# A change to a kernel

A Trainium2 kernel in raw Bass. Each change is traced through the code before it is run; then its result is given, and at the end why.

## The kernel

This version passes the check below. Parts that the changes do not touch are left out, as marked.

~~~python
# ... lines 1 to 3 stand in the diff
F32 = mybir.dt.float32
F32R = mybir.dt.float32r
U32 = mybir.dt.uint32
ALU = mybir.AluOpType
ACT = mybir.ActivationFunctionType
AX_X = mybir.AxisListType.X
P = 128
BANK = 512
LN_EPS = 1e-5
LN_OUT_EPS = 1e-6
RSQRT_MAGIC = 0x5F3759DF
ROW_PAD = 16
TOP = 2
ROWS = 256
class Shapes:
    def __init__(self, x, ctx, w_win, w_router, moe_w1, null_kv, wq1):
        self.B, self.N, self.D = x.shape
        self.M, self.C = ctx.shape[1], ctx.shape[2]
        self.TT = self.N // P
        self.T = self.B * self.TT
        self.DC = self.D // P
        self.CC = self.C // P
        self.H = 16
        self.DH0 = self.D // self.H
        self.KT0 = (self.M + self.N) // P
        self.DH1 = null_kv.shape[1]
        self.I1 = wq1.shape[1]
        self.KT1 = self.M // P
        self.FM = w_win.shape[1]
        self.E = w_router.shape[1]
        self.F = moe_w1.shape[2]
        self.FT = self.F // P
        self.MOST = -(-self.T * P // ROWS)
        self.REGION = self.MOST * ROWS
        self.TILES = TOP * self.T * P // ROWS + self.E - 1
# ... lines 39 to 46 stand in the diff
    def statistics_steps(self, dve, rows, eps):
        nc, n = self.nc, self.tiles
        dve.drain()
        for t in range(n):
            nc.vector.bn_stats(self.stats[:, t, :], rows(t))
        yield
        dve.drain()
# ... lines 54 to 60 stand in the diff
        nc.vector.tensor_scalar(half, var, -0.5, None, ALU.mult)
        dve.drain()
        nc.vector.tensor_scalar(guess.bitcast(U32), tmp.bitcast(U32), -1.0, float(RSQRT_MAGIC), ALU.mult, ALU.add)
        yield
        dve.drain()
        for _ in range(self.STEPS):
            nc.vector.tensor_tensor(tmp, guess, guess, ALU.mult)
            dve.drain()
            nc.vector.tensor_tensor(tmp, tmp, half, ALU.mult)
            dve.drain()
            nc.vector.scalar_tensor_tensor(out=guess, in0=tmp, scalar=1.5, in1=guess, op0=ALU.add, op1=ALU.mult)
# ... lines 72 to 80 stand in the diff
        yield
        dve.drain()
# ... lines 83 to 95 left out
        for _ in range(self.STEPS - 1):
            self.refine(dve)
# ... lines 98 to 112 stand in the diff
        norm.statistics(dve, lambda t: x[:, b * tiles + t, :], LN_EPS)
    for t in range(tiles):
        last = norm.apply(out[:, b * tiles + t, :], x[:, b * tiles + t, :], t)
    return last
class Router:
    def __init__(self, nc, s, sb):
        T, E, D = s.TT, s.E, s.D
        self.nc, self.s = nc, s
        self.w = sb("w", [P, s.DC, E])
        self.b = sb("b", [P, E])
        self.lower = sb("lower", [P, P])
        self.ones = sb("ones", [P, P])
# ... lines 125 to 177 stand in the diff
        dve.drain()
        for k in range(TOP):
# ... lines 180 to 195 left out
    def add_counts(self, dve, c, src):
        T, E = self.s.TT, self.s.E
        for t in range(T):
            dve.drain()
            self.nc.vector.tensor_tensor(self.run[:, c * T + t + 1, :], self.run[:, c * T + t, :],
                                         src[:, (T + t) * E:(T + t + 1) * E], ALU.add)
        dve.drain()
        return self.nc.vector.tensor_tensor(self.work[:], self.run[:, c * T:(c + 1) * T, :],
                                            src[:, 0:T * E].rearrange("p (t e) -> p t e", t=T), ALU.add)
# ... lines 205 to 212 left out
    def count_tiles(self, dve, row, short):
        E, MOST, nc = self.s.E, self.s.MOST, self.nc
# ... lines 215 to 220 left out
        dve.drain()
        nc.vector.reduce_sum(self.n_tiles[:], self.full[:], AX_X)
# ... lines 223 to 243 stand in the diff
                                self.unused[:].unsqueeze(1).to_broadcast([P, n, E]), ALU.mult)
    def list_starts(self, dve, first, n):
        nc, s = self.nc, self.s
        some = slice(first, first + n)
# ... lines 248 to 254 left out
    def end_starts(self, first, n):
        some = slice(first, first + n)
        return self.nc.vector.tensor_scalar(self.start_ids[:, some], self.tile_start[:, some],
                                            float(self.s.E * self.s.REGION), None, ALU.min)
def layer0(nc, s, g, bank, wide, dram):
    T, H, DH, N, D, B = s.TT, s.H, s.DH0, s.N, s.D, s.B
    ST = 64
# ... lines 262 to 271 left out
    MAXES = HQ * T * 2
    MAX_AHEAD = MAXES + 12
# ... lines 274 to 318 left out
    for n, at in enumerate(sorted(slots)):
# ... lines 320 to 328 left out
    for at in sorted(slots):
        if at[0] < 0:
            first_users[fill_bank[slots[at]]] = slots[at]
    with ExitStack() as ctx:
        def sb(name, shape, dt=F32):
            return ctx.enter_context(nc.sbuf_tensor("l0_" + name, shape, dt))
        def sem(name):
            return ctx.enter_context(nc.semaphore("l0_" + name))
# ... lines 337 to 345 left out
        w2 = sb("w2", [P, 8])
# ... lines 347 to 370 left out
        norm = Norm(nc, T, sb("stats", [P, T, 6]), sb("mv", [P, T, 2]), sb("work", [P, 4, T]))
# ... lines 372 to 389 left out
        misc_psum = sem("misc_psum")
# ... lines 391 to 419 left out
        with nc.Block() as block:
# ... lines 421 to 728 left out
            def _(dve):
# ... lines 730 to 872 left out
                for i in range(8):
# ... lines 874 to 879 stand in the diff
    KT = s.KT1
    SCALE = float(DH) ** -0.5
    GROUPS = s.B * PAIRS
# ... lines 883 to 886 left out
    router, scattered = g["router"], g["scattered"]
    rows_out, slot_ids, run = router.rows, router.slot_ids, router.run
    routed = rows_out[1][:, :, 0:D]
    E, WIDE = s.E, D + ROW_PAD
    ROUTED = s.B - 1
# ... lines 892 to 917 left out
    for c in range(ROUTED):
        first = (c + 1) * PAIRS + PAIRS - 1
# ... lines 920 to 929 left out
    with ExitStack() as ctx:
        def sb(name, shape, dt=F32):
# ... lines 932 to 947 stand in the diff
        q_sb = sb("q_sb", [P, 2, N])
        k_sb = sb("k_sb", [P, 2, s.M])
# ... lines 950 to 961 left out
        stats = sb("stats", [P, T, 6])
        mv = sb("mv", [P, T, 2])
# ... lines 964 to 969 stand in the diff
        rT, either, top, weight = router.rT, router.either, router.top, router.weight
# ... lines 971 to 984 left out
        misc_psum = sem("l1_misc_psum")
# ... lines 986 to 996 left out
        out_normed = sem("l1_out_normed")
# ... lines 998 to 1003 stand in the diff
        exped = sem("l1_exped")
# ... lines 1005 to 1014 left out
        def last_fill(*names):
            return fill_no[names] + 1
        with nc.Block() as block:
            @block.sync
            def _(sp):
                def load_context(b):
                    sp.dma_start(ctxT[:], dram["ctxT"][b].rearrange("(c p) n -> p c n", p=P)).then_inc(ctx_ready, 16)
                sp.dma_start(wq[:], dram["wq"].rearrange("(c p) n -> p c n", p=P)).then_inc(wq_loaded, 16)
                load_context(0)
                sp.dma_start(wk[:], dram["wkv"][:, 0:s.I1].rearrange("(c p) n -> p c n", p=P)).then_inc(wk_loaded, 16)
                sp.dma_start(wv[:], dram["wkv"][:, s.I1:2 * s.I1].rearrange("(c p) n -> p c n", p=P)).then_inc(wv_loaded, 16)
                sp.dma_start(wo[:], dram["wo"].rearrange("(c p) n -> p c n", p=P)).then_inc(wo_loaded, 16)
                sp.dma_start(w_router[:], dram["w_router"].rearrange("(c p) n -> p c n", p=P)).then_inc(router_loaded, 16)
                sp.dma_start(b_router[:], dram["b_router"].partition_broadcast(P)).then_inc(router_loaded, 16)
                sp.wait_ge(zeroed, 1)
                clear = g["xs_dram"].rearrange("(n p) d -> p n d", p=P)
                sp.dma_start(clear, zeros[:].unsqueeze(1).to_broadcast([P, clear.shape[1], WIDE])).then_inc(cleared, 16)
                for b in range(1, s.B):
                    sp.wait_ge(misc_psum, last_fill("k", b * PAIRS - 1))
                    load_context(b)
# ... lines 1035 to 1040 stand in the diff
                    n = i * T + t
                    if t == 0:
# ... lines 1043 to 1372 left out
            def _(dve):
# ... lines 1374 to 1381 left out
                def normalize(i, t):
# ... lines 1383 to 1387 left out
                    for j in range(2):
                        part = probs[:, i % 2, t, j, :]
                        last = nc.vector.tensor_scalar(part, part, pair_cols(recip, i, t)[:, j:j + 1], None, ALU.mult)
                    last.then_inc(p_ready, 1)
                def rank_experts():
                    dve.wait_ge(zeroed, 1)
                    router.compare(dve)
# ... lines 1395 to 1408 stand in the diff
                        last = nc.vector.scalar_tensor_tensor(out=x_t, in0=routed[:, t, :], scalar=gates[:, 3:4], in1=x_t,
                                                              op0=ALU.mult, op1=ALU.add)
                    if some[-1] == T - 1:
                        last.then_inc(residual_added, 1)
                def read_fill(at):
# ... lines 1414 to 1416 left out
                    kind, rest = what[0], what[1:]
                    dve.wait_ge(misc_psum, fill_no[what] + 1)
# ... lines 1419 to 1451 left out
                def add_output(b, some):
                    for t in some:
                        dve.wait_ge(bias_added, b * T + t + 1)
                        dve.wait_ge(scaled, b * T + t + 1)
                        nc.vector.tensor_tensor(tokens(b)[:, t, :], tokens(b)[:, t, :], rows[:, t, :], ALU.add)
# ... lines 1457 to 1487 left out
                def extra(b, p, r):
# ... lines 1489 to 1525 left out
                    if b >= 2:
# ... lines 1527 to 1537 left out
                        if at == (4, 1):
                            dve.wait_ge(scattered, 16 * TOP * T * c)
                            router.choose_slots(dve).then_inc(slots_ready, 1)
                    if b + 1 == s.B:
# ... lines 1542 to 1546 left out
                        if at == (6, 2):
                            dve.wait_ge(scattered, 16 * TOP * T * c)
                            router.choose_slots(dve).then_inc(slots_ready, 1)
                        if at == (6, 3):
                            dve.wait_ge(exped, c + 1)
                            router.weigh_tops(dve).then_inc(weights_ready, 1)
# ... lines 1553 to 1566 stand in the diff
                    pass
                norm_tokens(0, range(T))
                for i in range(-3, GROUPS):
                    for r in range(4):
# ... lines 1571 to 1576 left out
                            normalize(i + 1, r)
# ... lines 1578 to 1583 stand in the diff
    NB = T // TB
# ... lines 1585 to 1592 stand in the diff
    WIDE = D + ROW_PAD
    xs_dram = g["xs_dram"]
    OUT_ROWS = T * P
    out_rows = out.rearrange("b n d -> (b n) d")
    with ExitStack() as ctx:
        def sb(name, shape, dt=F32):
            return ctx.enter_context(nc.sbuf_tensor("moe_" + name, shape, dt))
        def sem(name):
# ... lines 1601 to 1616 stand in the diff
        rT_dve = sem("moe_rT_dve")
# ... lines 1618 to 1623 stand in the diff
        slots_ready = sem("moe_slots_ready")
# ... lines 1625 to 1627 left out
        w13_hi = sb("w13_hi", [P, SPLITS, 2 * s.DC, P], F32R)
# ... lines 1629 to 1643 stand in the diff
        w2_split = sem("moe_w2_split")
        xsT_psum = sem("moe_xsT_psum")
        xs_rounded = sem("moe_xs_rounded")
        xsT_ready = sem("moe_xsT_ready")
        places_ready = sem("moe_places_ready")
# ... lines 1649 to 1657 left out
        STEPS = TILES * FT
        LAST_B = NB - 1
        FIRST = s.FIRST
        CHAIN = {"rT": 10, "logits": 12, "counts": 17, "exp": 17, "scale": 21, "scatter": 22}
        last_tokens = g["x"][:, LAST_B * TB:(LAST_B + 1) * TB, :]
# ... lines 1663 to 1666 left out
        def tile_stored(queue, i):
            queue.wait_ge(y_stored[i % 2], 16 * HALVES * (i // 2 + 1))
        PIECES = STEPS // PIECE
        def hid(k):
            return up_bank(k)[:, ROWS:2 * ROWS]
        def arrived(k):
            return (k // PIECE) % W_SLOTS, slice(k % PIECE * P, (k % PIECE + 1) * P), k % PIECE
# ... lines 1674 to 1699 stand in the diff
                            sp.wait_ge(tiles_ready, 1)
# ... lines 1701 to 1712 stand in the diff
                sp.wait_ge(base_stored, 16 * NB)
# ... lines 1714 to 1716 left out
            def _(pe):
                def transposes(i):
# ... lines 1719 to 1724 stand in the diff
                                                       xs[:, i % 2, h, c * P:(c + 1) * P], g["ident"][:])
                    last.then_inc(xsT_psum, 1)
                def up(k):
                    i, f = divmod(k, FT)
                    pe.wait_ge(w13_split, k + 1)
# ... lines 1730 to 1738 left out
                def down(k):
                    i, f = divmod(k, FT)
# ... lines 1741 to 1746 stand in the diff
                    hi, lo = w2_hi[:, k % SPLITS, :], w2_lo[:, k % SPLITS, :]
# ... lines 1748 to 1755 left out
                def route_last(k):
# ... lines 1757 to 1763 left out
                    if k == CHAIN["logits"]:
# ... lines 1765 to 1769 left out
                                                        router.w[:, c, :], start=(c == 0), stop=(c == s.DC - 1))
# ... lines 1771 to 1779 stand in the diff
                    i, f = divmod(k, FT)
                    if k < STEPS:
                        if f == 0:
                            pe.wait_ge(xsT_ready, i + 1)
# ... lines 1784 to 1790 left out
            def _(act):
                def round_weights(k):
                    slot_k, cols, row = arrived(k)
                    if k % PIECE == 0:
                        act.wait_ge(w_ready[slot_k], 48 * (k // PIECE // W_SLOTS + 1))
                    nc.scalar.activation(w2_hi[:, k % SPLITS, :], w2[:, slot_k, row, :], ACT.Copy).then_inc(w2_rounded, 1)
                    nc.scalar.activation(w13_hi[:, k % SPLITS], w13[:, slot_k, :, cols], ACT.Copy).then_inc(w13_rounded, 1)
# ... lines 1798 to 1833 left out
            def _(dve):
                def split_down(k):
                    slot_k, _, row = arrived(k)
                    dve.wait_ge(w2_rounded, k + 1)
                    nc.vector.tensor_tensor(w2_lo[:, k % SPLITS, :], w2[:, slot_k, row, :],
                                            w2_hi[:, k % SPLITS, :].bitcast(F32), ALU.subtract).then_inc(w2_split, 1)
                def split_rows(i):
                    dve.wait_ge(xs_rounded, i + 1)
                    nc.vector.tensor_tensor(xs_lo[:, i % 2], bank(7).rearrange("p (c n) -> p c n", c=s.DC),
                                            xs_hi[:, i % 2].bitcast(F32), ALU.subtract).then_inc(xsT_ready, 1)
                    if i >= 3:
                        tile_stored(dve, i - 3)
                    nc.vector.tensor_scalar(places[:, i % 3, :], xs[:, i % 2, :, D], float(OUT_ROWS), None,
                                            ALU.add).then_inc(places_ready, 1)
                def evacuate_y(i):
# ... lines 1849 to 1851 left out
                    nc.vector.tensor_scalar(y_sb[:, i % 2].rearrange("p h d -> p (h d)"), y_bank(i), g["gates"][:, 3:4], None,
# ... lines 1853 to 1862 stand in the diff
                                                              scalar=g["gates"][:, 3:4], in1=last_tokens[:, t, :],
# ... lines 1864 to 1868 left out
                                                ALU.mult).then_inc(scaled_dve, 1)
# ... lines 1870 to 1878 stand in the diff
                    some = slice(FIRST, TILES)
# ... lines 1880 to 1883 left out
                first, second = range(0, TB // 2), range(TB // 2, TB)
                statistics = norm.fine_steps(dve, lambda t: last_tokens[:, t, :], LN_EPS)
# ... lines 1886 to 1894 stand in the diff
                        dve.drain()
# ... lines 1896 to 1912 left out
                    if k == 16:
# ... lines 1914 to 1920 stand in the diff
                    if k == 20:
# ... lines 1922 to 1936 left out
                    if k == 29:
                        router.list_starts(dve, FIRST, TILES - FIRST)
                        add_first_used()
                        router.end_starts(FIRST, TILES - FIRST).then_inc(tiles_ready, 1)
                    if k == 32:
# ... lines 1942 to 1957 stand in the diff
                    i, f = divmod(k, FT)
# ... lines 1959 to 1961 left out
                    if k >= 1:
                        dve.wait_ge(hid_rounded, k)
                        nc.vector.tensor_tensor(hid_lo[:, (k - 1) % 3, :], hid(k - 1),
                                                hid_hi[:, (k - 1) % 3, :].bitcast(F32), ALU.subtract).then_inc(hid_ready, 1)
# ... lines 1966 to 1974 left out
            def _(pool):
                def split_up(k):
                    slot_k, cols, _ = arrived(k)
                    pool.wait_ge(w13_rounded, k + 1)
                    nc.gpsimd.tensor_tensor(w13_lo[:, k % SPLITS], w13[:, slot_k, :, cols],
                                            w13_hi[:, k % SPLITS].bitcast(F32), ALU.subtract).then_inc(w13_split, 1)
                def scatter_rows(k, t):
                    nc.gpsimd.indirect_dma_start(
                        out=xs_dram, out_offset=bass.IndirectOffsetOnAxis(ap=slot_ids[:, k, t:t + 1], axis=0),
                        in_=router.rows[k][:, t, :], in_offset=None).then_inc(scattered, 16)
# ... lines 1985 to 2007 left out
                pool.wait_ge(scattered, 16 * TOP * TB * LAST_B)
# ... lines 2009 to 2020 left out
def flamingo(nc, dram, out):
    s = Shapes(dram["x"], dram["ctx"], dram["w_in"], dram["w_router"], dram["moe_w1"], dram["null_kv"], dram["wq"])
    with ExitStack() as ctx:
        def sb(name, shape, dt=F32):
            return ctx.enter_context(nc.sbuf_tensor(name, shape, dt))
        psum = ctx.enter_context(nc.psum_tensor("psum", [P, 8 * BANK], F32))
        def bank(i):
            return psum[:, i * BANK:(i + 1) * BANK]
# ... lines 2029 to 2032 left out
        g["router"] = Router(nc, s, lambda name, shape, dt=F32: sb("router_" + name, shape, dt))
# ... lines 2034 to 2042 stand in the diff
    import numpy as np
# ... lines 2044 to 2059 left out
    dram = {k[3:]: nc.dram_tensor(k, v.shape, mybir.dt.from_np(v.dtype), kind="ExternalInput").ap()
# ... lines 2061 to 2065 left out
~~~

## The check

Each version is built for the chip and then run in the instruction-level simulator with its race detector on. The run must end, and the outputs must be finite and agree with the reference within bounds. A version can fail by a data race, a semaphore race, a deadlock, NaN or inf, wrong values, a read of memory that it has not written, or a refusal by the build. The simulator fills memory that was never written with NaN and refuses most reads of bytes that still belong to an earlier tile.

## Change 1, to the kernel above

~~~diff
--- before.py
+++ after.py
@@ -1,3 +1,4 @@
+import math
 from contextlib import ExitStack
 import concourse.bass as bass
 from concourse import mybir
@@ -39,8 +40,9 @@
         self.FIRST = -(-(TOP * (self.T - self.TT) * P - self.E * (ROWS - 1)) // ROWS)
 class Norm:
     STEPS = 3
-    def __init__(self, nc, tiles, stats, mv, work):
+    def __init__(self, nc, tiles, stats, mv, work, guess=None):
         self.nc, self.tiles, self.stats, self.mv, self.work = nc, tiles, stats, mv, work
+        self.guess = work[:, 1, 0:tiles] if guess is None else guess
     def statistics(self, dve, rows, eps):
         for _ in self.statistics_steps(dve, rows, eps):
             pass
@@ -54,7 +56,8 @@
         for t in range(n):
             nc.vector.bn_aggr(self.mv[:, t, :], self.stats[:, t, :])
         dve.drain()
-        var, guess, half, tmp = (self.work[:, i, 0:n] for i in range(4))
+        var, half, tmp = (self.work[:, i, 0:n] for i in (0, 2, 3))
+        guess = self.guess
         nc.vector.tensor_scalar(var, self.mv[:, 0:n, 1], 1.0, eps, ALU.mult, ALU.add)
         dve.drain()
         nc.vector.tensor_scalar(tmp.bitcast(U32), var.bitcast(U32), 1, None, ALU.logical_shift_right)
@@ -72,9 +75,29 @@
             dve.drain()
         self.rstd = guess
         yield
+    def after_stats(self, dve, eps):
+        nc, n = self.nc, self.tiles
+        var, half, tmp = (self.work[:, i, 0:n] for i in (0, 2, 3))
+        guess = self.guess
+        dve.drain()
+        for t in range(n):
+            nc.vector.bn_aggr(self.mv[:, t, :], self.stats[:, t, :])
+        dve.drain()
+        nc.vector.tensor_scalar(var, self.mv[:, 0:n, 1], 1.0, eps, ALU.mult, ALU.add)
+        dve.drain()
+        nc.vector.tensor_scalar(tmp.bitcast(U32), var.bitcast(U32), 1, None, ALU.logical_shift_right)
+        nc.vector.tensor_scalar(half, var, -0.5, None, ALU.mult)
+        dve.drain()
+        nc.vector.tensor_scalar(guess.bitcast(U32), tmp.bitcast(U32), -1.0, float(RSQRT_MAGIC), ALU.mult, ALU.add)
+        yield
+        dve.drain()
+        for _ in range(self.STEPS):
+            self.refine(dve)
+        yield
     def fine_steps(self, dve, rows, eps):
         nc, n = self.nc, self.tiles
-        var, guess, half, tmp = (self.work[:, i, 0:n] for i in range(4))
+        var, half, tmp = (self.work[:, i, 0:n] for i in (0, 2, 3))
+        guess = self.guess
         dve.drain()
         for t in range(n):
             nc.vector.bn_stats(self.stats[:, t, :], rows(t))
@@ -98,15 +121,15 @@
         yield
     def refine(self, dve):
         nc, n = self.nc, self.tiles
-        _, guess, half, tmp = (self.work[:, i, 0:n] for i in range(4))
-        nc.vector.tensor_tensor(tmp, guess, guess, ALU.mult)
-        dve.drain()
-        nc.vector.tensor_tensor(tmp, tmp, half, ALU.mult)
+        guess, half, tmp = self.guess, self.work[:, 2, 0:n], self.work[:, 3, 0:n]
+        nc.vector.tensor_tensor(tmp, half, guess, ALU.mult)
+        dve.drain()
+        nc.vector.tensor_tensor(tmp, tmp, guess, ALU.mult)
         dve.drain()
         nc.vector.scalar_tensor_tensor(out=guess, in0=tmp, scalar=1.5, in1=guess, op0=ALU.add, op1=ALU.mult)
         dve.drain()
     def apply(self, out, row, t):
-        return self.nc.vector.tensor_scalar(out, row, self.mv[:, t, 0:1], self.work[:, 1, t:t + 1],
+        return self.nc.vector.tensor_scalar(out, row, self.mv[:, t, 0:1], self.guess[:, t:t + 1],
                                             ALU.subtract, ALU.mult)
 def norm_rows(dve, norm, x, out, b, tiles, with_statistics=True):
     if with_statistics:
@@ -125,53 +148,65 @@
         self.lower_expert = sb("lower_expert", [P, E, E])
         self.token_places = sb("token_places", [P, s.T])
         self.rT = sb("rT", [P, s.DC, s.N])
+        self.either = sb("either", [P, T, E])
+        self.weight = sb("weight", [P, TOP, T])
+        self.used = sb("used", [P, E + 1])
+        self.used_step = sb("used_step", [P, E])
+        self.done = sb("done", [P, E])
         self.logits = sb("logits", [P, T, E])
-        self.cmp = sb("cmp", [P, T, E, E])
-        self.tie = sb("tie", [P, T, E, E])
+        self.tied = sb("tied", [P, T, E, E])
         self.rank = sb("rank", [P, T, E])
-        self.chosen = sb("chosen", [P, TOP, T, E])
-        self.either = sb("either", [P, T, E])
         self.work = sb("work", [P, T, E])
         self.top = sb("top", [P, 4, T])
-        self.weight = sb("weight", [P, TOP, T])
         self.slot = sb("slot", [P, TOP, T])
+        self.unused = sb("unused", [P, E])
+        self.earlier_tiles = sb("earlier_tiles", [P, E])
         self.rows = [sb(f"rows_{k}", [P, T, D + ROW_PAD]) for k in range(TOP)]
         self.slot_ids = sb("slot_ids", [P, TOP, T], U32)
         self.run = sb("run", [P, s.T + 1, E])
         self.first_slot = sb("first_slot", [P, E])
         self.tile_no = sb("tile_no", [P, s.TILES])
         self.steps = sb("steps", [P, s.MOST])
-        self.counts = sb("counts", [P, E])
-        self.full = sb("full", [P, E, s.MOST])
-        self.n_tiles = sb("n_tiles", [P, E])
-        self.used = sb("used", [P, E + 1])
-        self.unused = sb("unused", [P, E])
-        self.sums = sb("sums", [P, 2, E])
-        self.past = sb("past", [P, s.TILES, E])
-        self.skipped = sb("skipped", [P, s.TILES, E])
-        self.tile_expert = sb("tile_expert", [P, s.TILES])
-        self.tile_start = sb("tile_start", [P, s.TILES])
         self.expert_ids = sb("expert_ids", [P, s.TILES], U32)
         self.start_ids = sb("start_ids", [P, s.TILES], U32)
+        self.place_small(sb)
+    def place_small(self, take):
+        s, T, E = self.s, self.s.TT, self.s.E
+        self.tie = take("tie", [P, T, E, E])
+        self.cmp = take("cmp", [P, T, E, E])
+        self.other = take("other", [P, T, E])
+        self.chosen = take("chosen", [P, TOP, T, E])
+        self.counts = take("counts", [P, E])
+        self.full = take("full", [P, E, s.MOST])
+        self.n_tiles = take("n_tiles", [P, E])
+        self.below = take("below", [P, E, E])
+        self.last_tile = take("last_tile", [P, E])
+        self.tile_expert = take("tile_expert", [P, s.TILES])
+        self.tile_start = take("tile_start", [P, s.TILES])
+        self.past = take("past", [P, s.TILES, E])
+        self.skipped = take("skipped", [P, s.TILES, E])
     def add_bias(self, src):
         T, E = self.s.TT, self.s.E
-        return self.nc.vector.tensor_tensor(self.logits[:], src[:, 0:T * E].rearrange("p (t e) -> p t e", t=T),
-                                            self.b[:].unsqueeze(1).to_broadcast([P, T, E]), ALU.add)
+        for out in (self.logits, self.other):
+            last = self.nc.vector.tensor_tensor(out[:], src[:, 0:T * E].rearrange("p (t e) -> p t e", t=T),
+                                                self.b[:].unsqueeze(1).to_broadcast([P, T, E]), ALU.add)
+        return last
     def compare(self, dve):
         T, E = self.s.TT, self.s.E
         mine = self.logits[:].unsqueeze(3).to_broadcast([P, T, E, E])
-        other = self.logits[:].unsqueeze(2).to_broadcast([P, T, E, E])
+        other = self.other[:].unsqueeze(2).to_broadcast([P, T, E, E])
         dve.drain()
         self.nc.vector.tensor_tensor(self.tie[:], other, mine, ALU.is_equal)
         return self.nc.vector.tensor_tensor(self.cmp[:], other, mine, ALU.is_gt)
     def break_ties(self, dve):
         T, E = self.s.TT, self.s.E
-        flat = self.tie[:].rearrange("p t e j -> p t (e j)")
-        dve.drain()
-        self.nc.vector.tensor_tensor(flat, flat, self.lower_expert[:].rearrange("p e j -> p (e j)").unsqueeze(1)
+        dve.drain()
+        self.nc.vector.tensor_tensor(self.tied[:].rearrange("p t e j -> p t (e j)"),
+                                     self.tie[:].rearrange("p t e j -> p t (e j)"),
+                                     self.lower_expert[:].rearrange("p e j -> p (e j)").unsqueeze(1)
                                      .to_broadcast([P, T, E * E]), ALU.mult)
         dve.drain()
-        return self.nc.vector.tensor_tensor(self.cmp[:], self.cmp[:], self.tie[:], ALU.add)
+        return self.nc.vector.tensor_tensor(self.cmp[:], self.cmp[:], self.tied[:], ALU.add)
     def rank_experts(self, dve):
         dve.drain()
         self.nc.vector.reduce_sum(self.rank[:], self.cmp[:], AX_X)
@@ -223,21 +258,18 @@
     def sum_tiles(self, dve):
         nc, E = self.nc, self.s.E
         dve.drain()
-        nc.vector.tensor_copy(self.sums[:, 0, :], self.n_tiles[:])
-        src, d = 0, 1
-        while d < E:
-            dve.drain()
-            nc.vector.tensor_copy(self.sums[:, 1 - src, 0:d], self.sums[:, src, 0:d])
-            nc.vector.tensor_tensor(self.sums[:, 1 - src, d:E], self.sums[:, src, d:E], self.sums[:, src, 0:E - d], ALU.add)
-            src, d = 1 - src, 2 * d
-        self.last_tile = self.sums[:, src, :]
-        self.other = self.sums[:, 1 - src, :]
+        nc.vector.tensor_tensor(self.below[:], self.n_tiles[:].unsqueeze(1).to_broadcast([P, E, E]), self.lower_expert[:],
+                                ALU.mult)
+        dve.drain()
+        nc.vector.reduce_sum(self.earlier_tiles[:], self.below[:], AX_X)
+        dve.drain()
+        nc.vector.tensor_tensor(self.last_tile[:], self.n_tiles[:], self.earlier_tiles[:], ALU.add)
     def list_experts(self, dve, first, n):
         nc, E = self.nc, self.s.E
         some = slice(first, first + n)
         dve.drain()
         nc.vector.tensor_tensor(self.past[:, some], self.tile_no[:, 0:n].unsqueeze(2).to_broadcast([P, n, E]),
-                                self.last_tile.unsqueeze(1).to_broadcast([P, n, E]), ALU.is_ge)
+                                self.last_tile[:].unsqueeze(1).to_broadcast([P, n, E]), ALU.is_ge)
         dve.drain()
         nc.vector.reduce_sum(self.tile_expert[:, some], self.past[:, some], AX_X)
         nc.vector.tensor_tensor(self.skipped[:, some], self.past[:, some],
@@ -874,6 +906,34 @@
                     weigh_unit(B - 1, i)
                 for h in range(2):
                     add_ffn(B - 1, h)
+class Stream:
+    PIECE = 2
+    W_SLOTS = 8
+    def __init__(self, nc, s, sb, sem, dram, xs_dram, router):
+        self.s, self.dram, self.xs_dram, self.router = s, dram, xs_dram, router
+        self.w13_flat = sb("w13", [P, self.W_SLOTS * 2 * s.DC * self.PIECE * P])
+        self.w2_flat = sb("w2", [P, self.W_SLOTS * self.PIECE * s.D])
+        self.w13 = self.w13_flat[:].rearrange("p (m a n) -> p m a n", m=self.W_SLOTS, a=2 * s.DC)
+        self.w2 = self.w2_flat[:].rearrange("p (m a n) -> p m a n", m=self.W_SLOTS, a=self.PIECE)
+        self.xs = sb("xs", [P, 2, ROWS // P, s.D + ROW_PAD])
+        self.w_ready = [sem(f"w_ready_{i}") for i in range(self.W_SLOTS)]
+        self.xs_ready = [sem(f"xs_ready_{i}") for i in range(2)]
+    def expert_of(self, sp, i):
+        return sp.value_load(self.router.expert_ids[0:1, i:i + 1], min_val=0, max_val=self.s.E - 1)
+    def load_weights(self, sp, m, e):
+        s, slot = self.s, m % self.W_SLOTS
+        first = m * self.PIECE % s.FT
+        cols = slice(first * P, (first + self.PIECE) * P)
+        sp.dma_start(self.w13[:, slot, 0:s.DC], self.dram["moe_w1"][bass.ds(e, 1), :, cols]
+                     .rearrange("o (c p) n -> p (o c) n", p=P)).then_inc(self.w_ready[slot], 16)
+        sp.dma_start(self.w13[:, slot, s.DC:2 * s.DC], self.dram["moe_w3"][bass.ds(e, 1), :, cols]
+                     .rearrange("o (c p) n -> p (o c) n", p=P)).then_inc(self.w_ready[slot], 16)
+        sp.dma_start(self.w2[:, slot], self.dram["moe_w2"][bass.ds(e, 1), cols, :]
+                     .rearrange("o (c p) n -> p (o c) n", p=P)).then_inc(self.w_ready[slot], 16)
+    def load_rows(self, sp, i):
+        first = sp.value_load(self.router.start_ids[0:1, i:i + 1], min_val=0, max_val=self.s.E * self.s.REGION)
+        sp.dma_start(self.xs[:, i % 2], self.xs_dram[bass.ds(first, ROWS), :].rearrange("(h p) d -> p h d", p=P)
+                     ).then_inc(self.xs_ready[i % 2], 16)
 def layer1(nc, s, g, bank, wide, dram, out):
     T, H, DH, N, D = s.TT, s.H, s.DH1, s.N, s.D
     PAIRS = H // 2
@@ -932,16 +992,18 @@
             return ctx.enter_context(nc.sbuf_tensor("l1_" + name, shape, dt))
         def sem(name):
             return ctx.enter_context(nc.semaphore(name))
-        wq = sb("wq", [P, s.DC, s.I1])
-        wk = sb("wk", [P, s.CC, s.I1])
-        wv = sb("wv", [P, s.CC, s.I1])
+        stream = g["stream"]
+        half = s.CC * s.I1
+        wk = stream.w13_flat[:, 0:half].rearrange("p (c n) -> p c n", c=s.CC)
+        wv = stream.w13_flat[:, half:2 * half].rearrange("p (c n) -> p c n", c=s.CC)
+        wq = stream.w2_flat[:, 0:s.DC * s.I1].rearrange("p (c n) -> p c n", c=s.DC)
+        ctxT = stream.w2_flat[:, s.DC * s.I1:s.DC * s.I1 + s.CC * s.M].rearrange("p (c n) -> p c n", c=s.CC)
         wo = sb("wo", [P, PAIRS, D])
         null_k = sb("null_k", [P, DH])
         null_v = sb("null_v", [P, 1])
         w_null = sb("w_null", [P, s.DC, H])
         w_null_v = sb("w_null_v", [P, D])
         ln_bias = sb("ln_bias", [P, D])
-        ctxT = sb("ctxT", [P, s.CC, s.M])
         rows = sb("rows", [P, T, D])
         xT = sb("xT", [P, s.DC, N])
         v_sb = sb("v_sb", [P, KT, s.I1])
@@ -964,6 +1026,7 @@
         work = sb("work", [P, 4, T])
         norm = Norm(nc, T, stats, mv, work)
         norm_out = Norm(nc, T, sb("out_stats", [P, T, 6]), sb("out_mv", [P, T, 2]), sb("out_work", [P, 4, T]))
+        norm_last = g["norm_last"]
         zeros = sb("zeros", [P, WIDE])
         ln_scale, w_router, b_router = g["ln_scale"], router.w, router.b
         lower, ones, lower_expert, token_places = router.lower, router.ones, router.lower_expert, router.token_places
@@ -998,6 +1061,7 @@
         router_loaded = sem("l1_router_loaded")
         cleared = sem("l1_rows_cleared")
         zeroed = sem("l1_zeroed")
+        listed = sem("l1_first_tiles_listed")
         routed_ready = sem("l1_routed_ready")
         either_ready = sem("l1_either_ready")
         tops = sem("l1_tops")
@@ -1035,6 +1099,16 @@
                 for b in range(ROUTED):
                     sp.wait_ge(residual_added, b + 1)
                     sp.dma_start(out[b].rearrange("(t p) n -> p t n", p=P), tokens(b)).then_inc(g["base_stored"], 16)
+                sp.wait_ge(listed, 1)
+                sp.wait_ge(misc_psum, last_fill("k", GROUPS - 1))
+                for m in range(stream.W_SLOTS):
+                    if m * stream.PIECE % s.FT == 0:
+                        e = stream.expert_of(sp, m * stream.PIECE // s.FT)
+                    stream.load_weights(sp, m, e)
+                    if m == 1:
+                        sp.wait_ge(scattered, 16 * TOP * T * ROUTED)
+                        stream.load_rows(sp, 0)
+                        stream.load_rows(sp, 1)
             @block.tensor
             def _(pe):
                 def scores(i, t):
@@ -1395,14 +1469,16 @@
                     router.break_ties(dve)
                     router.rank_experts(dve).then_inc(either_ready, 1)
                 def note_used():
-                    done, used, unused = router.other, router.used, router.unused
+                    done, used, unused = router.done, router.used, router.unused
                     dve.drain()
-                    nc.vector.tensor_scalar(done, router.last_tile, float(s.FIRST), None, ALU.min)
+                    nc.vector.tensor_scalar(done[:], router.last_tile[:], float(s.FIRST), None, ALU.min)
                     nc.vector.tensor_scalar(unused[:], router.n_tiles[:], float(-ROWS), float(s.REGION), ALU.mult, ALU.add)
                     nc.vector.memset(used[:, E:E + 1], 0.0)
                     dve.drain()
                     nc.vector.tensor_copy(used[:, 0:1], done[:, 0:1])
                     nc.vector.tensor_tensor(used[:, 1:E], done[:, 1:E], done[:, 0:E - 1], ALU.subtract)
+                    dve.drain()
+                    nc.vector.tensor_tensor(router.used_step[:], used[:, 1:E + 1], used[:, 0:E], ALU.subtract)
                 def add_residual(c, some):
                     for t in some:
                         x_t = tokens(c)[:, t, :]
@@ -1553,14 +1629,11 @@
                             add_residual(c, range(T))
                         if at == (7, 0):
                             router.count_tiles(dve, ROUTED * T, ROWS - 1)
-                        if at == (7, 1):
                             router.sum_tiles(dve)
                             note_used()
-                        if at == (7, 2):
                             router.list_experts(dve, 0, s.FIRST)
-                        if at == (7, 3):
                             router.list_starts(dve, 0, s.FIRST)
-                            router.end_starts(0, s.FIRST)
+                            router.end_starts(0, s.FIRST).then_inc(listed, 1)
                     if at == (7, 0):
                         keep_null_probs(b)
                 for _ in token_statistics(0):
@@ -1578,6 +1651,9 @@
                         if r != 1:
                             read_fill((i, r, 0))
                         read_fill((i, r, 1))
+                for t in range(T):
+                    dve.wait_ge(g["out_psum"], t + 1)
+                    nc.vector.bn_stats(norm_last.stats[:, t, :], bank(t)[:, 0:D])
 def experts(nc, s, g, bank, dram, out):
     T, D, E, N, B = s.T, s.D, s.E, s.N, s.B
     TB = s.TT
@@ -1585,8 +1661,6 @@
     HALVES = ROWS // P
     TILES, MOST = s.TILES, s.MOST
     FT = s.FT
-    PIECE = 2
-    W_SLOTS = 8
     SPLITS = 8
     AHEAD = 5
     DELAY = 2
@@ -1601,16 +1675,15 @@
             return ctx.enter_context(nc.semaphore(name))
         router, scattered = g["router"], g["scattered"]
         slot_ids, base_stored = router.slot_ids, g["base_stored"]
-        expert_ids, start_ids = router.expert_ids, router.start_ids
+        stream = g["stream"]
+        PIECE, W_SLOTS = stream.PIECE, stream.W_SLOTS
+        w13, w2, xs, w_ready, xs_ready = stream.w13, stream.w2, stream.xs, stream.w_ready, stream.xs_ready
         places = sb("places", [P, 3, HALVES], U32)
-        w13 = sb("w13", [P, W_SLOTS, 2 * s.DC, PIECE * P])
-        w2 = sb("w2", [P, W_SLOTS, PIECE, D])
-        rows = sb("rows", [P, TB, D])
         routed = sb("routed", [P, TB, D])
-        norm = Norm(nc, TB, sb("stats", [P, TB, 6]), sb("mv", [P, TB, 2]), sb("work", [P, 4, TB]))
-        norm_out = Norm(nc, TB, sb("out_stats", [P, TB, 6]), sb("out_mv", [P, TB, 2]), sb("out_work", [P, 4, TB]))
+        norm, norm_out = g["norm_rows"], g["norm_last"]
         tiles_ready = sem("moe_tiles_ready")
         out_read = sem("moe_out_read")
+        first_read = sem("moe_first_out_read")
         routed_ready = sem("moe_routed_ready")
         rT_psum = sem("moe_rT_psum")
         rT_act = sem("moe_rT_act")
@@ -1618,6 +1691,7 @@
         logits_psum = sem("moe_logits_psum")
         either_ready = sem("moe_either_ready")
         counts_psum = sem("moe_counts_psum")
+        counts_read = sem("moe_counts_read")
         tops = sem("moe_tops")
         exped = sem("moe_exped")
         weights_ready = sem("moe_weights_ready")
@@ -1629,15 +1703,12 @@
         w13_lo = sb("w13_lo", [P, SPLITS, 2 * s.DC, P], F32R)
         w2_hi = sb("w2_hi", [P, SPLITS, D], F32R)
         w2_lo = sb("w2_lo", [P, SPLITS, D], F32R)
-        xs = sb("xs", [P, 2, HALVES, WIDE])
         xs_hi = sb("xs_hi", [P, 2, s.DC, ROWS], F32R)
         xs_lo = sb("xs_lo", [P, 2, s.DC, ROWS], F32R)
         gate = sb("gate", [P, 3, ROWS])
         hid_hi = sb("hid_hi", [P, 3, ROWS], F32R)
         hid_lo = sb("hid_lo", [P, 3, ROWS], F32R)
         y_sb = sb("y_sb", [P, 2, HALVES, D])
-        w_ready = [sem(f"moe_w_ready_{i}") for i in range(W_SLOTS)]
-        xs_ready = [sem(f"moe_xs_ready_{i}") for i in range(2)]
         w13_rounded = sem("moe_w13_rounded")
         w2_rounded = sem("moe_w2_rounded")
         w13_split = sem("moe_w13_split")
@@ -1674,26 +1745,11 @@
         with nc.Block() as block:
             @block.sync
             def _(sp):
-                def load_weights(m):
-                    if m >= W_SLOTS:
-                        sp.wait_ge(w13_split, PIECE * (m - W_SLOTS + 1))
-                        sp.wait_ge(w2_split, PIECE * (m - W_SLOTS + 1))
-                    first = m * PIECE % FT
-                    for dst, name in ((w13[:, m % W_SLOTS, 0:s.DC], "moe_w1"), (w13[:, m % W_SLOTS, s.DC:2 * s.DC], "moe_w3")):
-                        sp.dma_start(dst, dram[name][bass.ds(e, 1), :, first * P:(first + PIECE) * P]
-                                     .rearrange("o (c p) n -> p (o c) n", p=P)).then_inc(w_ready[m % W_SLOTS], 16)
-                    sp.dma_start(w2[:, m % W_SLOTS], dram["moe_w2"][bass.ds(e, 1), first * P:(first + PIECE) * P, :]
-                                 .rearrange("o (c p) n -> p (o c) n", p=P)).then_inc(w_ready[m % W_SLOTS], 16)
                 def load_rows(i):
-                    if i >= 2:
-                        sp.wait_ge(xsT_ready, i - 1)
-                        sp.wait_ge(places_ready, i - 1)
-                    first = sp.value_load(start_ids[0:1, i:i + 1], min_val=0, max_val=E * s.REGION)
-                    sp.dma_start(xs[:, i % 2], xs_dram[bass.ds(first, ROWS), :].rearrange("(h p) d -> p h d", p=P)
-                                 ).then_inc(xs_ready[i % 2], 16)
-                sp.wait_ge(scattered, 16 * TOP * TB * LAST_B)
-                load_rows(0)
-                for m in range(PIECES):
+                    sp.wait_ge(xsT_ready, i - 1)
+                    sp.wait_ge(places_ready, i - 1)
+                    stream.load_rows(sp, i)
+                for m in range(W_SLOTS, PIECES):
                     i, part = divmod(m * PIECE, FT)
                     if part == 0:
                         if i == FIRST:
@@ -1701,12 +1757,12 @@
                         if i == FIRST + 2:
                             sp.wait_ge(base_ready, 1)
                             sp.dma_start(out[LAST_B].rearrange("(t p) n -> p t n", p=P), last_tokens).then_inc(base_stored, 16)
-                        e = sp.value_load(expert_ids[0:1, i:i + 1], min_val=0, max_val=E - 1)
-                        if i >= 2 and i != FIRST:
+                        e = stream.expert_of(sp, i)
+                        if i != FIRST:
                             load_rows(i)
-                    load_weights(m)
-                    if m == 1:
-                        load_rows(1)
+                    sp.wait_ge(w13_split, PIECE * (m - W_SLOTS + 1))
+                    sp.wait_ge(w2_split, PIECE * (m - W_SLOTS + 1))
+                    stream.load_weights(sp, m, e)
                     if i == FIRST and part == FT - PIECE:
                         sp.wait_ge(scattered, 16 * TOP * T)
                         load_rows(FIRST)
@@ -1719,6 +1775,8 @@
                     pe.wait_ge(xs_ready[i % 2], 16 * (i // 2 + 1))
                     if i >= 1:
                         pe.wait_ge(xsT_ready, i)
+                    if i == CHAIN["counts"] // FT + 1:
+                        pe.wait_ge(counts_read, 1)
                     for c in range(s.DC):
                         for h in range(HALVES):
                             last = nc.tensor.transpose(bank(7)[:, c * ROWS + h * P:c * ROWS + (h + 1) * P],
@@ -1741,6 +1799,8 @@
                     pe.wait_ge(w2_split, k + 1)
                     pe.wait_ge(hid_ready, k + 1)
                     if f == 0 and i == 0:
+                        pe.wait_ge(first_read, 1)
+                    if f == 0 and i == 1:
                         pe.wait_ge(out_read, 1)
                     if f == 0 and i >= 2:
                         pe.wait_ge(y_ready, i - 1)
@@ -1771,9 +1831,10 @@
                         last.then_inc(logits_psum, 1)
                     if k == CHAIN["counts"]:
                         pe.wait_ge(either_ready, 1)
+                        pe.wait_ge(xsT_ready, CHAIN["counts"] // FT + 1)
                         flat = router.either[:].rearrange("p t e -> p (t e)")
-                        nc.tensor.matmul(bank(3)[:, 0:TB * E], router.lower[:], flat, start=True, stop=True)
-                        nc.tensor.matmul(bank(3)[:, TB * E:2 * TB * E], router.ones[:], flat, start=True, stop=True
+                        nc.tensor.matmul(bank(7)[:, 0:TB * E], router.lower[:], flat, start=True, stop=True)
+                        nc.tensor.matmul(bank(7)[:, TB * E:2 * TB * E], router.ones[:], flat, start=True, stop=True
                                          ).then_inc(counts_psum, 1)
                 transposes(0)
                 for k in range(STEPS + DELAY):
@@ -1853,10 +1914,31 @@
                                             ALU.mult).then_inc(y_ready, 1)
                 def add_output(some):
                     for t in some:
-                        last = nc.vector.scalar_tensor_tensor(out=last_tokens[:, t, :], in0=rows[:, t, :],
-                                                              scalar=norm_out.work[:, 1, t:t + 1], in1=last_tokens[:, t, :],
+                        nc.vector.scalar_tensor_tensor(out=bank(t)[:, 0:D], in0=bank(t)[:, 0:D], scalar=norm_out.mv[:, t, 0:1],
+                                                       in1=g["ln_scale"][:], op0=ALU.subtract, op1=ALU.mult)
+                    dve.drain()
+                    for t in some:
+                        last = nc.vector.scalar_tensor_tensor(out=last_tokens[:, t, :], in0=bank(t)[:, 0:D],
+                                                              scalar=norm_out.guess[:, t:t + 1], in1=last_tokens[:, t, :],
                                                               op0=ALU.mult, op1=ALU.add)
                     return last
+                def take_small(name, shape):
+                    n = math.prod(shape[1:])
+                    if name in ("tie", "past"):
+                        src = bank(3)[:, 0:n]
+                    elif name in ("cmp", "skipped"):
+                        src = bank(3)[:, BANK // 2:BANK // 2 + n]
+                    else:
+                        taken = small_end[0]
+                        small_end[0] = taken + n
+                        assert taken + n <= BANK
+                        src = bank(2)[:, taken:taken + n]
+                    if len(shape) == 2:
+                        return src
+                    axes = ("a", "b", "c")[0:len(shape) - 1]
+                    return src.rearrange(f"p ({' '.join(axes)}) -> p {' '.join(axes)}", **dict(zip(axes, shape[1:])))
+                small_end = [TB * E]
+                router.place_small(take_small)
                 def add_residual(some):
                     for t in some:
                         last = nc.vector.scalar_tensor_tensor(out=last_tokens[:, t, :], in0=routed[:, t, :],
@@ -1870,9 +1952,7 @@
                 def join_tables():
                     dve.drain()
                     nc.vector.tensor_tensor(router.n_tiles[:], router.n_tiles[:], router.used[:, 0:E], ALU.subtract)
-                    nc.vector.tensor_tensor(router.unused[:], router.used[:, 1:E + 1], router.used[:, 0:E], ALU.subtract)
-                    dve.drain()
-                    nc.vector.tensor_tensor(router.unused[:], router.unused[:], router.n_tiles[:], ALU.subtract)
+                    nc.vector.tensor_tensor(router.unused[:], router.used_step[:], router.n_tiles[:], ALU.subtract)
                     dve.drain()
                     nc.vector.tensor_scalar(router.unused[:], router.unused[:], float(ROWS), float(s.REGION), ALU.mult, ALU.add)
                 def add_first_used():
@@ -1886,9 +1966,9 @@
                 def route_last(k):
                     if k == 0:
                         dve.drain()
-                        add_output(first)
+                        add_output(first).then_inc(first_read, 1)
                     if k == 1:
-                        add_output(second)
+                        add_output(second).then_inc(out_read, 1)
                     if k in (2, 3, 4, 6):
                         next(statistics)
                     if k == 7:
@@ -1914,7 +1994,7 @@
                         router.compare_tops(dve).then_inc(tops, 1)
                     if k == 17:
                         dve.wait_ge(counts_psum, 1)
-                        router.add_counts(dve, LAST_B, bank(3))
+                        router.add_counts(dve, LAST_B, bank(7)).then_inc(counts_read, 1)
                     if k == 18:
                         dve.wait_ge(scattered, 16 * TOP * TB * LAST_B)
                         router.choose_slots(dve).then_inc(slots_ready, 1)
@@ -1942,16 +2022,11 @@
                         add_residual(first)
                     if k == 33:
                         add_residual(second).then_inc(base_ready, 1)
-                dve.wait_ge(g["out_psum"], TB)
-                for _ in norm_out.statistics_steps(dve, lambda t: bank(t)[:, 0:D], LN_OUT_EPS):
-                    pass
+                rest = norm_out.after_stats(dve, LN_OUT_EPS)
+                next(rest)
                 split_down(0)
                 split_rows(0)
-                for t in range(TB):
-                    last = nc.vector.scalar_tensor_tensor(out=rows[:, t, :], in0=bank(t)[:, 0:D],
-                                                          scalar=norm_out.mv[:, t, 0:1], in1=g["ln_scale"][:],
-                                                          op0=ALU.subtract, op1=ALU.mult)
-                last.then_inc(out_read, 1)
+                next(rest)
                 for k in range(1, AHEAD):
                     split_down(k)
                 for k in range(STEPS + 1):
@@ -2034,9 +2109,16 @@
         g["ln_scale"] = sb("ln_scale", [P, s.D])
         g["base_stored"] = ctx.enter_context(nc.semaphore("base_stored"))
         g["out_psum"] = ctx.enter_context(nc.semaphore("out_psum"))
+        norm_at = 3 * BANK + BANK // 2
+        for name, first in (("norm_last", norm_at), ("norm_rows", norm_at + 16 * s.TT)):
+            part = psum[:, first:first + 12 * s.TT]
+            g[name] = Norm(nc, s.TT, sb(name + "_stats", [P, s.TT, 6]), part[:, 6 * s.TT:8 * s.TT].rearrange("p (t k) -> p t k", t=s.TT),
+                           part[:, 8 * s.TT:12 * s.TT].rearrange("p (k t) -> p k t", k=4), sb(name + "_guess", [P, s.TT])[:])
         g["scattered"] = ctx.enter_context(nc.semaphore("rows_scattered"))
         xs_dram = nc.dram_tensor("moe_sorted_x", [s.E * s.REGION + ROWS, s.D + ROW_PAD], F32).ap()
         g["xs_dram"] = xs_dram
+        g["stream"] = Stream(nc, s, lambda name, shape: sb("moe_" + name, shape),
+                             lambda name: ctx.enter_context(nc.semaphore("moe_" + name)), dram, xs_dram, g["router"])
         layer1(nc, s, g, bank, wide, dram, out)
         experts(nc, s, g, bank, dram, out)
 def kernel(**inputs):
~~~

### Trace

1. Hunks, in order.
 - `import math`.
 - `Norm` gets `guess`, separate from `work`; new `after_stats`; `refine` reorders its two products; `apply` reads `self.guess`.
 - `Router`: `place_small` makes `tie, cmp, other, chosen, counts, full, n_tiles, below, last_tile, tile_expert, tile_start, past, skipped`; `tied`, `done`, `used_step`, `earlier_tiles` are SBUF.
 - `sum_tiles` becomes multiply, reduce, add.
 - `Stream` owns `w13`, `w2`, `xs`, `w_ready`, `xs_ready`. Layer 1's `wk`, `wv`, `wq`, `ctxT` alias its flats.
 - Layer 1's sync queue loads pieces 0 to 7 and row tiles 0 and 1 after `listed`; the (7,1) to (7,3) work moves to (7,0); `bn_stats` of banks 0 to TT-1 moves to its end.
 - `experts`: `first_read`, `counts_read`; counts go to bank 7; norms and small tables go to PSUM banks 2 and 3.

2. Sizes. The bank-7 view `(c n)` with n = 256 in 512 columns gives DC = 2, D = 256. The preloaded 8 pieces cover 16 steps, and `if i != FIRST: load_rows(i)` from m = 8 is consistent with FT = 8: `divmod(16, 8)` is (2, 0), so `e` is set and row tile 2 is loaded next after 0 and 1. Plausible sizes are TT = 4 and E = 8; the shapes themselves are not printed.

3. Do the aliases fit? `w13_flat` is 8*4*256 = 8192 columns and `w2_flat` 8*2*256 = 4096. With I1 = 1024, CC = 4, M = 512: wk + wv = 8192; wq + ctxT = 2048 + 2048 = 4096. An exact fit. Layer 1's SBUF grows mostly by `xs` (2*2*272*4 = 4352 bytes) and about 1 KiB of `tied`; the total cannot be formed.

4. Can piece 0 overwrite live weights? SP waits `misc_psum >= last_fill("k", GROUPS - 1)`. The same kind of wait at `k`, `b*PAIRS-1` already releases `ctxT`, so v fills of a batch precede it. For `wq` the last q fill must precede the last k fill; the order of fills stands in omitted lines. Matmuls complete in program order, as the Trainium skill's TensorE page states, so an earlier q fill would be covered. No printed line shows a violation.

5. `listed`: incremented by `end_starts` after `list_starts`, once in the last batch at (7,0). SP then value-loads `expert_ids` and `start_ids`. Between the newly adjacent calls, `sum_tiles`, `note_used` and `list_experts` each begin with `dve.drain()`; `used_step` follows a drain behind `used`. The head of `list_starts` is omitted, but it followed `list_experts` directly before except for other slot work. The SP order is `residual_added`, `listed`, k fill, then `scattered` 16*TOP*T*ROUTED; none depends on the loads behind it.

6. Removed waits: pieces m < 8 never had split waits; m >= 8 keeps `PIECE*(m-W_SLOTS+1)`. m = 8 waits 2 splits, m = 23 waits 32. `load_rows(i)` keeps `xsT_ready, i-1` and `places_ready, i-1`; tiles 0 and 1 never had them. At i = FIRST, SP still waits `tiles_ready` before `expert_of`. Each slot gets 48 per use, matching ACT's wait of 48*(k//PIECE//W_SLOTS+1).

7. PSUM norm storage. `norm_at` is bank 3, column 256. `norm_last` mv sits at 280..287, work at 288..303; `norm_rows` mv at 344..351, work at 352..367. Layer 1's output in bank 3 ends at column 255. No norm value is written to these until `after_stats`; `stats` and `guess` are SBUF, so the layer-1 `bn_stats` write SBUF only.

8. Does any Vector instruction take two PSUM tensors? The Trainium skill's PSUM page says the second would read as zeros.
 - `refine`: half(PSUM)*guess(SBUF); tmp(PSUM)*guess; tmp with guess. One each. The old form `tmp*half` survives in `statistics_steps`, but `experts` now calls `after_stats` and `fine_steps`. The omitted part of `fine_steps` has 13 lines, and iterations go through `self.refine`.
 - `add_output`: bank(t) with `ln_scale`; then bank(t) with `last_tokens`. The mv operand is a pointer scalar, not counted.
 - `compare`: `other`(PSUM) against `logits`(SBUF). `break_ties`: tie*lower_expert to `tied`; cmp+tied.
 - `sum_tiles`: n_tiles*lower_expert; n_tiles+earlier_tiles. `list_experts`: tile_no against last_tile; past*unused. `join_tables`: n_tiles-used; used_step-n_tiles.
 All have one. This explains SBUF twins such as `tied` and `earlier_tiles`. Uses of `chosen`, `counts` and `tile_start` in omitted lines stay unseen.

9. Do the small tables fit? Bank 2 starts at TB*E = 32; then 32 + 64 + 8 + 64 + 8 + 64 + 8 + 23 + 23 = 294, end 326 <= 512. tie and cmp are 4*64 = 256 columns each, filling the halves of bank 3; past and skipped are 23*8 = 184. cmp covers both norms, whose last reads come before the chain's transposes at k = 10. Every PSUM output is 4 bytes wide, so narrow PSUM writes do not arise.

10. Bank collisions on 2 and 3? Counts were the late TensorE writer of bank 3; they now go to bank 7. rT and logits precede `add_bias`, which waits for them. Which banks rT uses and how `routed_ready` is waited for are omitted, so an overlap with `apply` reading mv cannot be decided.

11. Banks 0 and 1 for y: down at tile 0 waits `first_read`, incremented at Vector k = 0 after tokens 0 and 1 have been read; tile 1 waits `out_read` at k = 1, tiles 2 on wait `y_ready`. Does TensorE deadlock on them? down(0) runs at k = DELAY = 2; Vector gets through k = 0 and 1 needing up(0) and up(1), through `gate_done` and `hid_rounded, 1`, and both are issued before down(0). It does not.

12. Bank 7: at k = 17, `xsT_ready >= 3` was already required by up(16), so this wait is met; ACT's read precedes it through `xs_rounded`. Then transposes(3) waits `counts_read, 1`, since 17//8+1 = 3. Vector adds counts at k = 17. The risk: if transposes(3) were issued at f = 0 of tile 2, TensorE would wait before issuing counts. The issue point is in omitted lines; `xsT_ready` 4 is needed only at k = 24, so six steps remain for it. Between transposes(2) and counts no other write enters the bank. The last read by `add_counts` carries the increment, and earlier ones are in order on the same engine.

13. Statistics: Vector waits `out_psum, t+1` before reading bank(t), while TensorE may write only later banks. `after_stats` drains, aggregates, and its two yields match the two `next(rest)` calls; `refine` ends in a drain before add_output at k = 0. `add_output` drains between writing bank(t) and rereading it. `refine` computes var*guess*guess, the same value to rounding.

14. Weighing. No printed line yields a fault. The riskiest access is the weight load over `wq`/`wk`/`ctxT`, closed by the `last_fill("k", GROUPS - 1)` wait if q precedes k; next is bank 7, closed by `xsT_ready` and `counts_read`. The forecast is a pass, with residual doubt in fill order and the omitted transpose position.

Verdict before the run: it passes the check (chance of passing: 72 in 100).

### Result

The version failed with a data race.

~~~text
RaceCondition: Single-core race (core 0)
READ(psum) without proper synchronization with prior op WRITE(psum) which is DVE instruction #2314, but this READ is only synchronized with DVE instructions through #2313.
Prior Instruction I-21218 : DVE TensorTensor out=[dt.float32@psum_set+1224:[[4096, 128], [1, 8]]] in=[dt.float32@psum_set+1224:[[4096, 128], [1, 8]], dt.float32@router_used_set:[[9, 128], [1, 8]]] op=AluOpType.subtract 
Current Instruction I-21219 : DVE TensorTensor out=[dt.float32@router_unused_set:[[8, 128], [1, 8]]] in=[dt.float32@router_used_step_set:[[8, 128], [1, 8]], dt.float32@psum_set+1224:[[4096, 128], [1, 8]]] op=AluOpType.subtract 
~~~

## Trying a fix

The message names two adjacent Vector instructions. DVE #2314 subtracts `router.used[:, 0:E]` from `router.n_tiles` in place at element 1224 of PSUM. That is bank 2's start, 1024, plus 200: 32 + 32 (`other`) + 64 (`chosen`) + 8 (`counts`) + 64 (`full`), with TB = 4, E = 8, MOST = 8. The next instruction reads it to form `router.unused`, synchronized only through #2313. In `join_tables` the old code formed the difference of `used` first, then drained, then subtracted `n_tiles`. The change precomputes that difference as `used_step` and removed the drain with the line. Queue order does not make the written value visible, so a drain is needed between the two subtractions. The new `note_used`, `sum_tiles`, `after_stats`, `break_ties` and `add_output` drain between dependent instructions and show no such slip.

~~~diff
--- before.py
+++ after.py
@@ -1953,4 +1953,5 @@
                     dve.drain()
                     nc.vector.tensor_tensor(router.n_tiles[:], router.n_tiles[:], router.used[:, 0:E], ALU.subtract)
+                    dve.drain()
                     nc.vector.tensor_tensor(router.unused[:], router.used_step[:], router.n_tiles[:], ALU.subtract)
                     dve.drain()
~~~

The drain completes the write of `n_tiles` before `used_step - n_tiles` reads it; the later drain still covers `unused`. It adds no semaphore count and no memory, and Vector waits only for its own earlier work, so it brings no deadlock. The remaining risk is a second fault behind this one, in left-out lines such as `list_starts` or `add_first_used`, or in the PSUM overlays. That risk is moderate, and a pass is likely. Chance of passing: 88 in 100.

The patched version passed the check.

The run confirms that `join_tables` passes with the drain between its two subtractions; the patched version was not run on a chip. The patch cures the fault and keeps the whole change, `used_step` included. The run does not show which other drains are needed. The printed hunks show no further place to mend, and what the left-out head of `list_starts` orders remains unseen.

## Why change 1 failed

The deciding rule, on the Trainium skill's VectorE page, is that queue order does not make a same-engine read-after-write safe. Before the change, the instruction between the write of `n_tiles` and the drain read only `used`. The deleted `dve.drain()` stood before the first reader of `n_tiles` and protected it. A chip would likely be harmed too: that page reports stale values in about the last 32 bf16 columns just written, and this tensor has 8 elements. No chip run of this version is shown.

The trace in hindsight. Step 8 stopped short. Its count of PSUM inputs for this function holds, but it quoted the pair as "`join_tables`: n_tiles-used; used_step-n_tiles" and asked only whether each instruction has one PSUM input. That the second reads what the first has just written was not tested. Step 1 left the `join_tables` hunk out of its list, and no step listed what went with its removed lines.

The drain that remains after the pair stands behind the reader. Reading the new body top to bottom would have shown this before the run.

Step 5 made the right check for `sum_tiles`, `note_used` and `list_experts`, but not for this function. Step 14's "No printed line yields a fault" is therefore false. It ranked the weight loads and bank 7 as the main risks, and the message concerns neither. The patched version passed with both left as they were. The offsets in steps 7 and 9 recount correctly. Step 13 misnames one product: `refine` computes `half*guess*guess`, where `half` is -0.5 times `var`, and not var*guess*guess. Its conclusion, that the reordered product has the same value to rounding, holds.

To carry over. When a Vector computation is hoisted out of a chain and its drain is deleted with it, check every write that stood before the deleted drain for a reader behind it that no other drain or wait now covers, whether or not the two are neighbours. The deleted drain may also have ordered an older write that the hoisted instruction never touched.
